# A change to a kernel

A Trainium2 kernel in Tile. Each change is traced through the code before it is run; then its result is given, and at the end why.

## The inputs

From the reference program:

~~~python
kernel_name = 'mk_conv_preact_d2_conv_nchw384_25aa02'
def setup_inputs(seed: int = 0):
    np.random.seed(seed)
    _w = jnp.asarray
    def _rec_inputs():
        import jax
        import jax.numpy as jnp
        _gk = jax.random.key(seed)
        x = -0.0001538 + 1 * jax.random.normal(jax.random.fold_in(_gk, 1), (4, 384, 64, 64), jnp.float32)
        return x
    x = _rec_inputs()
    def _L0_conv_setup():
        import jax, jax.numpy as jnp
        import numpy as np
        DIM = 384
        D_STATE = 16
        D_CONV = 4
        EXPAND = 2
        D_INNER = EXPAND * DIM
        DT_RANK = DIM // 16
        B_SZ, H_SP, W_SP = (4, 64, 64)
        def _silu(v):
            return v * jax.nn.sigmoid(v)
        key = jax.random.key(seed)
        ks = jax.random.split(key, 12)
        s = lambda k, shape, scale: jax.random.normal(k, shape, dtype=jnp.float32) * scale
        x = jax.random.normal(ks[0], (B_SZ, DIM, H_SP, W_SP), dtype=jnp.float32)
        inputs = {'x': x, 'ln_w': jnp.ones((DIM,), jnp.float32), 'ln_b': jnp.zeros((DIM,), jnp.float32), 'in_proj_w': s(ks[1], (2 * D_INNER, DIM), DIM ** (-0.5)), 'conv_w': s(ks[2], (D_INNER, 1, D_CONV), D_CONV ** (-0.5)), 'conv_b': s(ks[3], (D_INNER,), 0.02), 'x_proj_w': s(ks[4], (DT_RANK + 2 * D_STATE, D_INNER), D_INNER ** (-0.5)), 'dt_w': s(ks[5], (D_INNER, DT_RANK), DT_RANK ** (-0.5)), 'dt_b': s(ks[6], (D_INNER,), 0.5) - 4.0, 'A_log': jnp.log(jnp.broadcast_to(jnp.arange(1, D_STATE + 1, dtype=jnp.float32), (D_INNER, D_STATE))), 'D': jnp.ones((D_INNER,), jnp.float32), 'out_proj_w': s(ks[7], (DIM, D_INNER), D_INNER ** (-0.5))}
        return inputs
    _L0_conv_all = _L0_conv_setup()
    _L0_conv_in = {k: v for k, v in _L0_conv_all.items() if k in ('ln_w', 'ln_b', 'in_proj_w', 'conv_w', 'conv_b', 'x_proj_w', 'dt_w', 'dt_b', 'A_log', 'D', 'out_proj_w', )}
    del _L0_conv_all
    def _L1_conv_setup():
        import jax, jax.numpy as jnp
        import numpy as np
        K, P, S, HEADS = (3, 1, 2, 12)
        key = jax.random.key(seed)
        ks = jax.random.split(key, 6)
        B, C, H, W = (8, 384, 64, 64)
        k4h = K ** 4 * HEADS
        return {'x': jax.random.normal(ks[0], (B, C, H, W), jnp.float32), 'attn_w': jax.random.normal(ks[1], (k4h, C), jnp.float32) * 0.02, 'attn_b': jnp.zeros((k4h,), jnp.float32), 'conv_w': jax.random.normal(ks[2], (K * K * C, C), jnp.float32) * np.sqrt(2.0 / (K * K * C)), 'proj_w': jax.random.normal(ks[3], (C, C), jnp.float32) * 0.02, 'proj_b': jnp.zeros((C,), jnp.float32)}
    _L1_conv_all = _L1_conv_setup()
    _L1_conv_in = {k: v for k, v in _L1_conv_all.items() if k in ('attn_w', 'attn_b', 'conv_w', 'proj_w', 'proj_b', )}
    del _L1_conv_all
    return {
        "x": x,
        "L0_conv_ln_w": _L0_conv_in["ln_w"],
        "L0_conv_ln_b": _L0_conv_in["ln_b"],
        "L0_conv_in_proj_w": _L0_conv_in["in_proj_w"],
        "L0_conv_conv_w": _L0_conv_in["conv_w"],
        "L0_conv_conv_b": _L0_conv_in["conv_b"],
        "L0_conv_x_proj_w": _L0_conv_in["x_proj_w"],
        "L0_conv_dt_w": _L0_conv_in["dt_w"],
        "L0_conv_dt_b": _L0_conv_in["dt_b"],
        "L0_conv_A_log": _L0_conv_in["A_log"],
        "L0_conv_D": _L0_conv_in["D"],
        "L0_conv_out_proj_w": _L0_conv_in["out_proj_w"],
        "L1_conv_attn_w": _L1_conv_in["attn_w"],
        "L1_conv_attn_b": _L1_conv_in["attn_b"],
        "L1_conv_conv_w": _L1_conv_in["conv_w"],
        "L1_conv_proj_w": _L1_conv_in["proj_w"],
        "L1_conv_proj_b": _L1_conv_in["proj_b"],
    }
~~~

## The kernel

This version passes the check below. Parts that the changes do not touch are left out, as marked.

~~~python
import concourse.bass as bass
import concourse.tile as tile
from concourse import mybir
from concourse._compat import with_exitstack
F32 = mybir.dt.float32
AF = mybir.ActivationFunctionType
ALU = mybir.AluOpType
AX = mybir.AxisListType
P = 128
C = 384
NCB = C // P
DI = 768
NJ = DI // P
NS = 16
RK = 24
KC = 4
TM = 241
CG = 32
NQ = DI // CG
NG = NS // 4
# ... lines 21 to 81 stand in the diff
    lnb = load("lnb", [P, NCB])
    win = load("win", [P, NCB, 2 * DI])
    cw = load("cw", [P, NJ, KC])
# ... lines 85 to 93 stand in the diff
    wout = load("wout", [P, NJ, NCB, P])
    cdiag = wp.tile([P, NJ, KC, P], F32, tag="cdiag", name="cdiag")
# ... lines 96 to 324 stand in the diff
    B, _, H, W = out.shape
    NR = 4
    NW = W // 2
    NT = H // (2 * NR)
    ROWS = 2 * NR + 1
    NA = HEADS * KK * KK
    NH = NA // 2
    scale = float(HD) ** -0.5
    _, ident, _, _ = consts
    wp = ctx.enter_context(tc.tile_pool(name="wp1", bufs=1))
    io = ctx.enter_context(tc.tile_pool(name="io1", bufs=2))
    act = ctx.enter_context(tc.tile_pool(name="act1", bufs=2))
    pa = ctx.enter_context(tc.tile_pool(name="pa", bufs=1, space=bass.MemoryType.PSUM))
    pv = ctx.enter_context(tc.tile_pool(name="pv", bufs=2, space=bass.MemoryType.PSUM))
    pt = ctx.enter_context(tc.tile_pool(name="pt", bufs=2, space=bass.MemoryType.PSUM))
    po = ctx.enter_context(tc.tile_pool(name="po", bufs=2, space=bass.MemoryType.PSUM))
    def load(name, shape):
        t = wp.tile(shape, F32, tag=name, name=name)
        nc.sync.dma_start(t, w[name])
        return t
    wa = load("wa", [P, NCB, NA])
    ab = load("ab", [1, NA])
    wv = load("wv", [P, NCB, KK, C])
    wpr = load("wpr", [P, NCB, NCB, P])
    pb = load("pb", [P, NCB])
    ones = wp.tile([1, P], F32, tag="ones", name="ones")
    nc.gpsimd.memset(ones, 1.0)
    nc.vector.tensor_scalar_mul(wa, wa, 0.25)
    carry = None
    for b in range(B):
        for t in range(NT):
            first, last = t == 0, t == NT - 1
            lo = 1 if first else 0
            xr = io.tile([P, NCB, ROWS, W], F32, tag="xr", name="xr")
            for cb in range(NCB):
                nc.sync.dma_start(
                    xr[:, cb, lo:, :],
                    x1[b, :, (2 * NR * t + lo - 1) * W : (2 * NR * t + ROWS - 1) * W].rearrange(
                        "(p cb) (r w) -> p cb r w", cb=NCB, w=W
                    )[:, cb],
                )
            xp = act.tile([P, 3, NCB, ROWS, NW], F32, tag="xp", name="xp")
            nc.gpsimd.memset(xp[:, 0, :, :, 0:1], 0.0)
            if first:
                nc.gpsimd.memset(xp[:, :, :, 0, :], 0.0)
            for kj in range(3):
                j0 = 1 if kj == 0 else 0
                w0 = 2 * j0 + kj - 1
                for odd in range(2):
                    r0 = 1 if odd else 2 * lo
                    i0 = NR + 1 if odd else lo
                    i1 = ROWS if odd else NR + 1
                    nc.scalar.activation(
                        xp[:, kj, :, i0:i1, j0:],
                        xr[:, :, r0:ROWS:2, w0 : W - 2 + kj : 2],
                        AF.Identity,
                        bias=bi1[:, b : b + 1],
                        scale=sc1[:, b : b + 1],
                    )
            xf = xp.rearrange("p kj cb r w -> p kj cb (r w)")
            def pixel(q):
                ki, kj = divmod(q, 3)
                row = (0, NR + 1, 1)[ki]
                return xf[:, kj, :, row * NW : (row + NR) * NW]
            t2 = act.tile([P, NCB, NR * NW], F32, tag="t2", name="t2")
            t3 = act.tile([P, NCB, NR * NW], F32, tag="t3", name="t3")
            nc.vector.tensor_add(t2, pixel(4), pixel(5))
            nc.vector.tensor_add(t3, pixel(7), pixel(8))
            nc.vector.tensor_add(t2, t2, t3)
            psa = pa.tile([P, 2, 512], F32, tag="psa", name="psa")
            for h in range(2):
                nc.tensor.matmul(
                    psa[:, h, :NH], ones, ab[:, h * NH : (h + 1) * NH], start=True, stop=False
                )
                for cb in range(NCB):
                    nc.tensor.matmul(
                        psa[:, h, :NH],
                        t2[:, cb, :],
                        wa[:, cb, h * NH : (h + 1) * NH],
                        start=False,
                        stop=(cb == NCB - 1),
                    )
            at = act.tile([P, 2, NH // KK, KK], F32, tag="at", name="at")
            mx = act.tile([P, 2, NH // KK], F32, tag="mx", name="mx")
            for h in range(2):
                logits = psa[:, h, :NH].rearrange("p (a q) -> p a q", q=KK)
                nc.vector.reduce_max(mx[:, h, :], logits, AX.X)
                nc.vector.tensor_sub(
                    at[:, h], logits, mx[:, h, :].unsqueeze(2).to_broadcast([P, NH // KK, KK])
                )
            nc.scalar.activation(at, at, AF.Exp, scale=scale)
            rs = act.tile([P, 2, NH // KK], F32, tag="rs", name="rs1")
            nc.vector.reduce_sum(rs, at, AX.X)
            nc.vector.reciprocal(rs, rs)
            nc.vector.tensor_mul(at, at, rs.unsqueeze(3).to_broadcast([P, 2, NH // KK, KK]))
            a4 = at.rearrange("p h a q -> p (h a q)").rearrange("p (n o q) -> p n o q", n=HEADS, q=KK)
            acc = act.tile([P, KK, C], F32, tag="acc", name="acc")
            for q in range(KK):
                pix = pixel(q)
                psv = pv.tile([P, C], F32, tag="psv", name="psv")
# ... lines 425 to 432 left out
                prod = acc if q == 0 else act.tile([P, KK, C], F32, tag="prod", name="prod", bufs=3)
                nc.vector.tensor_mul(
                    prod.rearrange("p o (n d) -> p n o d", d=HD),
                    a4[:, :, :, q : q + 1].to_broadcast([P, HEADS, KK, HD]),
                    psv.rearrange("p (n d) -> p n d", d=HD).unsqueeze(2).to_broadcast([P, HEADS, KK, HD]),
# ... lines 438 to 442 left out
            if first:
# ... lines 444 to 447 left out
            for o in range(KK):
                ki, kj = divmod(o, 3)
                pst = pt.tile([P, NCB, P], F32, tag="pst", name="pst")
                for cb in range(NCB):
                    nc.tensor.transpose(pst[:, cb, :], acc[:, o, cb * P : (cb + 1) * P], ident)
                dst = fold[:, :, ki : ki + 2 * NR - 1 : 2, kj : kj + W - 1 : 2]
                nc.vector.tensor_add(dst, dst, pst.rearrange("p cb (r w) -> p cb r w", w=NW))
            carry = fold
            ot = io.tile([P, NCB, ROWS, W], F32, tag="ot", name="ot")
            spans = [(lo, 2 * NR)] + ([(2 * NR, ROWS)] if last else [])
            for r0, r1 in spans:
                n = (r1 - r0) * W
                for cb in range(NCB):
                    pso = po.tile([P, 512], F32, tag="pso", name="pso")
                    for cc in range(NCB):
                        nc.tensor.matmul(
                            pso[:, :n],
                            wpr[:, cc, cb, :],
                            fold[:, cc, r0:r1, 1 : W + 1],
                            start=(cc == 0),
                            stop=(cc == NCB - 1),
                        )
                    nc.vector.scalar_tensor_tensor(
                        ot[:, cb, r0:r1, :],
                        pso[:, :n].rearrange("p (r w) -> p r w", w=W),
                        pb[:, cb : cb + 1],
                        xr[:, cb, r0:r1, :],
                        ALU.add,
                        ALU.add,
                    )
            hi = spans[-1][1]
            y0 = 2 * NR * t - 1
            for cb in range(NCB):
                nc.sync.dma_start(
                    out[b].rearrange("(p cb) h w -> p cb h w", cb=NCB)[:, cb, y0 + lo : y0 + hi, :],
                    ot[:, cb, lo:hi, :],
                )
@with_exitstack
def layers(ctx, tc, w, out):
    nc = tc.nc
    x = w["x"]
    B, _, H, W = x.shape
    dram = ctx.enter_context(tc.tile_pool(name="dram", bufs=1, space=bass.MemoryType.DRAM))
    cp = ctx.enter_context(tc.tile_pool(name="cp", bufs=1))
    x1 = dram.tile([B, C, H * W], F32, tag="x1", name="x1")
    blk12 = cp.tile([P, P], F32, tag="blk12", name="blk12")
    nc.sync.dma_start(blk12, w["blk12"])
    ident = cp.tile([P, P], F32, tag="ident", name="ident")
    nc.sync.dma_start(ident, w["ident"])
    eps = cp.tile([P, 1], F32, tag="eps", name="eps")
    nc.gpsimd.memset(eps, 1e-5)
    one = cp.tile([P, 1], F32, tag="one", name="one")
    nc.gpsimd.memset(one, 1.0)
    sc1 = cp.tile([P, B], F32, tag="sc1", name="sc1")
    bi1 = cp.tile([P, B], F32, tag="bi1", name="bi1")
    consts = (blk12, ident, eps, one)
    mamba_layer(tc, x.rearrange("b c h w -> b c (h w)"), w, x1, sc1, bi1, consts)
    outlook_layer(tc, x1, w, out, sc1, bi1, consts)
def layouts(inputs):
    import numpy as np
    g = {k: np.asarray(v) for k, v in inputs.items()}
    c = np.ascontiguousarray
    def inner(v):
        v = v.reshape(NJ, P, *v.shape[1:])
        return c(np.swapaxes(v, 0, 1))
    a = {}
    a["x"] = c(g["x"])
    a["lnw"] = c(g["L0_conv_ln_w"].reshape(P, NCB))
    a["lnb"] = c(g["L0_conv_ln_b"].reshape(P, NCB))
    a["win"] = c(g["L0_conv_in_proj_w"].T.reshape(P, NCB, 2 * DI))
    a["cw"] = inner(g["L0_conv_conv_w"].reshape(DI, KC))
    a["cbias"] = inner(g["L0_conv_conv_b"])
    wx = g["L0_conv_x_proj_w"]
    a["wx"] = inner(np.concatenate([wx[RK:], wx[:RK]], 0).T)
    a["wdt"] = c(g["L0_conv_dt_w"].T)
    a["dtb"] = inner(g["L0_conv_dt_b"])
    a["alog"] = c(
        g["L0_conv_A_log"].reshape(NQ, CG, NG, 4).transpose(3, 1, 0, 2).reshape(P, NQ, NG)
    )
    a["dvec"] = inner(g["L0_conv_D"])
    a["wout"] = c(inner(g["L0_conv_out_proj_w"].T).reshape(P, NJ, P, NCB).transpose(0, 1, 3, 2))
    a["wa"] = c(g["L1_conv_attn_w"].T.reshape(P, NCB, -1))
    a["ab"] = c(g["L1_conv_attn_b"].reshape(1, -1))
    a["wv"] = c(g["L1_conv_conv_w"].reshape(KK, C, C).transpose(2, 0, 1).reshape(P, NCB, KK, C))
    wpr = g["L1_conv_proj_w"].T.reshape(NCB, P, P, NCB)
    a["wpr"] = c(wpr.transpose(1, 0, 3, 2))
    a["pb"] = c(g["L1_conv_proj_b"].reshape(P, NCB))
    f = np.float32
    a["ident"] = np.eye(P, dtype=f)
    a["avg"] = np.full((P, P), 1.0 / C, f)
# ... lines 538 to 546 stand in the diff
    import concourse.bacc as bacc
    from concourse.bass_utils import run_bass_kernel_spmd
    arrays = {f"in_{k}": v for k, v in layouts(inputs).items()}
    nc = bacc.Bacc("TRN2", target_bir_lowering=False, num_devices=1)
    w = {
        k[3:]: nc.dram_tensor(k, v.shape, F32, kind="ExternalInput").ap() for k, v in arrays.items()
    }
    out = nc.dram_tensor("out", arrays["in_x"].shape, F32, kind="ExternalOutput").ap()
    with tile.TileContext(nc) as tc:
        layers(tc, w, out)
    r = run_bass_kernel_spmd(nc, [arrays], core_ids=[0])
    return r.results[0]["out"]
~~~

## The check

Each version is built for the chip and then run in the instruction-level simulator with its race detector on. The run must end, and the outputs must be finite and agree with the reference within bounds. A version can fail by a data race, a semaphore race, a deadlock, NaN or inf, wrong values, a read of memory that it has not written, or a refusal by the build. The simulator fills memory that was never written with NaN and refuses most reads of bytes that still belong to an earlier tile. Tile gives a tile its slot at its first write; tiles of one tag take their slots in the order in which the code first writes them, while other ready work may be reordered; a deadlock over slots is found when the kernel is built.

## Change 1, to the kernel above

~~~diff
--- before.py
+++ after.py
@@ -21,61 +21,82 @@
 HEADS = 12
 HD = C // HEADS
 KK = 9
-def group_norm_coeffs(nc, small, psum, blk12, eps, mv, sc, bi):
+class InOrder:
+    def __init__(self, tc, engine):
+        self.tc = tc
+        self.engine = engine
+    def __getattr__(self, name):
+        issue = getattr(self.engine, name)
+        def call(*args, **kwargs):
+            return self.tc.keep_in_program_order(issue(*args, **kwargs))
+        return call
+def group_norm_coeffs(pe, ve, gp, small, psum, blk12, mhalf, mv, sc, bi):
     pm = psum.tile([P, 2, TM], F32, tag="mm", name="pm")
     for cb in range(NCB):
-        nc.tensor.matmul(pm[:, 0, 0:1], blk12, mv[:, cb, 0:1], start=(cb == 0), stop=(cb == NCB - 1))
+        pe.matmul(pm[:, 0, 0:1], blk12, mv[:, cb, 0:1], start=(cb == 0), stop=(cb == NCB - 1))
     mg = small.tile([P, 1], F32, tag="mg", name="mg")
-    nc.vector.tensor_copy(mg, pm[:, 0, 0:1])
+    ve.tensor_copy(mg, pm[:, 0, 0:1])
     dev = small.tile([P, NCB], F32, tag="dev", name="dev")
-    nc.vector.tensor_scalar(dev, mv[:, :, 0], mg, None, ALU.subtract)
-    nc.vector.tensor_mul(dev, dev, dev)
-    nc.vector.tensor_add(dev, dev, mv[:, :, 1])
+    ve.tensor_scalar(dev, mv[:, :, 0], mg, None, ALU.subtract)
+    ve.tensor_mul(dev, dev, dev)
+    ve.tensor_add(dev, dev, mv[:, :, 1])
     pv = psum.tile([P, 2, TM], F32, tag="mm", name="pv")
     for cb in range(NCB):
-        nc.tensor.matmul(pv[:, 0, 0:1], blk12, dev[:, cb : cb + 1], start=(cb == 0), stop=(cb == NCB - 1))
-    sd = small.tile([P, 1], F32, tag="sd", name="sd")
-    nc.scalar.activation(sd, pv[:, 0, 0:1], AF.Sqrt, bias=eps)
-    nc.vector.reciprocal(sc, sd)
-    nc.vector.scalar_tensor_tensor(bi, mg, -1.0, sc, ALU.mult, ALU.mult)
+        pe.matmul(pv[:, 0, 0:1], blk12, dev[:, cb : cb + 1], start=(cb == 0), stop=(cb == NCB - 1))
+    ve.tensor_scalar_add(sc, pv[:, 0, 0:1], 1e-5)
+    gp.tensor_tensor(sc, sc, mhalf, ALU.pow)
+    ve.scalar_tensor_tensor(bi, mg, -1.0, sc, ALU.mult, ALU.mult)
 @with_exitstack
 def mamba_layer(ctx, tc, x, w, x1, sc1, bi1, consts):
     nc = tc.nc
     B, _, L = x.shape
     blk12, ident, eps, one = consts
+    pe, ve, ae, gp, sp = (
+        InOrder(tc, e) for e in (nc.tensor, nc.vector, nc.scalar, nc.gpsimd, nc.sync)
+    )
     wp = ctx.enter_context(tc.tile_pool(name="wp", bufs=1))
     small = ctx.enter_context(tc.tile_pool(name="small", bufs=2))
-    io = ctx.enter_context(tc.tile_pool(name="io", bufs=4))
+    io = ctx.enter_context(tc.tile_pool(name="io", bufs=3))
     front = ctx.enter_context(tc.tile_pool(name="front", bufs=1))
     cross = ctx.enter_context(tc.tile_pool(name="cross", bufs=2))
     rep = ctx.enter_context(tc.tile_pool(name="rep", bufs=3))
     scan = ctx.enter_context(tc.tile_pool(name="scan", bufs=5))
     dram = ctx.enter_context(tc.tile_pool(name="dscr", bufs=3, space=bass.MemoryType.DRAM))
     pmm = ctx.enter_context(tc.tile_pool(name="pmm", bufs=2, space=bass.MemoryType.PSUM))
-    prx = ctx.enter_context(tc.tile_pool(name="prx", bufs=1, space=bass.MemoryType.PSUM))
+    pbb = ctx.enter_context(tc.tile_pool(name="pbb", bufs=1, space=bass.MemoryType.PSUM))
     pda = ctx.enter_context(tc.tile_pool(name="pda", bufs=1, space=bass.MemoryType.PSUM))
     py = ctx.enter_context(tc.tile_pool(name="py", bufs=1, space=bass.MemoryType.PSUM))
-    def load(name, shape, engine=nc.sync):
+    def load(name, shape):
         t = wp.tile(shape, F32, tag=name, name=name)
-        engine.dma_start(t, w[name])
+        sp.dma_start(t, w[name])
         return t
+    mhalf = wp.tile([P, 1], F32, tag="mhalf", name="mhalf")
+    gp.memset(mhalf, -0.5)
+    XT = 256
+    NX = L // XT
     coeffs = {}
-    XT = 256
-    def x_stats(b):
-        st = small.tile([P, NCB, L // XT, 6], F32, tag="xst", name="xst", bufs=1)
-        for i in range(L // XT):
-            xs = io.tile([P, NCB, XT], F32, tag="xt", name="xs")
-            nc.sync.dma_start(xs, x[b, :, i * XT : (i + 1) * XT].rearrange("(p cb) l -> p cb l", cb=NCB))
-            for cb in range(NCB):
-                nc.vector.bn_stats(st[:, cb, i, :], xs[:, cb, :])
+    xstats = {}
+    def x_load(b, i):
+        if i == 0:
+            xstats[b] = small.tile([P, NCB, NX, 6], F32, tag="xst", name="xst", bufs=1)
+        xs = io.tile([P, NCB, XT], F32, tag="xt", name="xs")
+        sp.dma_start(xs, x[b, :, i * XT : (i + 1) * XT].rearrange("(p cb) l -> p cb l", cb=NCB))
+        return xs
+    def x_stat(b, i, xs):
+        st = xstats[b]
+        for cb in range(NCB):
+            ve.bn_stats(st[:, cb, i, :], xs[:, cb, :])
+    def x_coeffs(b):
         mv = small.tile([P, NCB, 2], F32, tag="mv", name="mv")
         for cb in range(NCB):
-            nc.vector.bn_aggr(mv[:, cb, :], st[:, cb].rearrange("p a s -> p (a s)"))
+            ve.bn_aggr(mv[:, cb, :], xstats[b][:, cb].rearrange("p a s -> p (a s)"))
         sc = small.tile([P, 1], F32, tag="sc0", name="sc0")
         bi = small.tile([P, 1], F32, tag="bi0", name="bi0")
-        group_norm_coeffs(nc, small, pmm, blk12, eps, mv, sc, bi)
+        group_norm_coeffs(pe, ve, gp, small, pmm, blk12, mhalf, mv, sc, bi)
         coeffs[b] = (sc, bi)
-    x_stats(0)
+    for i in range(NX):
+        x_stat(0, i, x_load(0, i))
+    x_coeffs(0)
     avg = load("avg", [P, P])
     onesc = load("onesc", [P, 1])
     lnw = load("lnw", [P, NCB])
@@ -85,9 +106,8 @@
     cbias = load("cbias", [P, NJ])
     wx = load("wx", [P, NJ, 2 * NS + RK])
     wdt = wp.tile([2 * NS + RK, DI], F32, tag="wdt", name="wdt")
-    nc.sync.dma_start(wdt[2 * NS :, :], w["wdt"])
+    sp.dma_start(wdt[2 * NS :, :], w["wdt"])
     dtb = load("dtb", [P, NJ])
-    erep = load("erep", [P, 4, P])
     ssum = load("ssum", [P, CG])
     alog = load("alog", [P, NQ, NG])
     dvec = load("dvec", [P, NJ])
@@ -96,229 +116,369 @@
     ddiag = wp.tile([P, NJ, P], F32, tag="ddiag", name="ddiag")
     for j in range(NJ):
         for k in range(KC):
-            nc.gpsimd.tensor_scalar(cdiag[:, j, k, :], ident, cw[:, j, k : k + 1], None, ALU.mult)
-        nc.gpsimd.tensor_scalar(ddiag[:, j, :], ident, dvec[:, j : j + 1], None, ALU.mult)
+            gp.tensor_scalar(cdiag[:, j, k, :], ident, cw[:, j, k : k + 1], None, ALU.mult)
+        gp.tensor_scalar(ddiag[:, j, :], ident, dvec[:, j : j + 1], None, ALU.mult)
     aneg = wp.tile([P, NQ, NG], F32, tag="aneg", name="aneg")
-    nc.scalar.activation(aneg, alog, AF.Exp)
-    nc.vector.tensor_scalar_mul(aneg, aneg, -1.0)
-    mhalf = wp.tile([P, 1], F32, tag="mhalf", name="mhalf")
-    nc.gpsimd.memset(mhalf, -0.5)
+    ae.activation(aneg, alog, AF.Exp)
+    ve.tensor_scalar_mul(aneg, aneg, -1.0)
+    chunks = [(b, ci, t0, min(TM, L - t0)) for b in range(B) for ci, t0 in enumerate(range(0, L, TM))]
+    NC = -(-L // TM)
+    NU = NQ // 2
     halo = {}
-    def front_part(b, t0, t):
-        sc, bi = coeffs[b]
-        xt = io.tile([P, NCB, XT], F32, tag="xt", name="xt")
-        nc.sync.dma_start(xt[:, :, :t], x[b, :, t0 : t0 + t].rearrange("(p cb) l -> p cb l", cb=NCB))
-        u = front.tile([P, NCB, TM], F32, tag="u", name="u")
-        nc.scalar.activation(u[:, :, :t], xt[:, :, :t], AF.Identity, bias=bi, scale=sc)
-        ps = pmm.tile([P, 2, TM], F32, tag="mm", name="ps_ln")
+    class Chunk:
+        pass
+    live = {}
+    def f_load(c):
+        c.xt = io.tile([P, NCB, XT], F32, tag="xt", name="xt")
+        sp.dma_start(
+            c.xt[:, :, : c.t], x[c.b, :, c.t0 : c.t0 + c.t].rearrange("(p cb) l -> p cb l", cb=NCB)
+        )
+    def f_norm(c):
+        t = c.t
+        sc, bi = coeffs[c.b]
+        c.u = u = front.tile([P, NCB, TM], F32, tag="u", name="u")
+        ae.activation(u[:, :, :t], c.xt[:, :, :t], AF.Identity, bias=bi, scale=sc)
+        c.ps = pmm.tile([P, 2, TM], F32, tag="mm", name="ps_ln")
         for cb in range(NCB):
-            nc.tensor.matmul(ps[:, 0, :t], avg, u[:, cb, :t], start=(cb == 0), stop=(cb == NCB - 1))
-        nc.vector.tensor_sub(u[:, :, :t], u[:, :, :t], ps[:, 0:1, :t].to_broadcast([P, NCB, t]))
-        sq = front.tile([P, NCB, TM], F32, tag="sq", name="sq")
-        nc.scalar.activation(sq[:, :, :t], u[:, :, :t], AF.Square)
-        half = (t + 1) // 2
-        spans = [(0, half), (half, t - half)]
+            pe.matmul(c.ps[:, 0, :t], avg, u[:, cb, :t], start=(cb == 0), stop=(cb == NCB - 1))
+    def f_center(c):
+        t, u = c.t, c.u
+        ve.tensor_sub(u[:, :, :t], u[:, :, :t], c.ps[:, 0:1, :t].to_broadcast([P, NCB, t]))
+        c.sq = front.tile([P, NCB, TM], F32, tag="sq", name="sq")
+        ae.activation(c.sq[:, :, :t], u[:, :, :t], AF.Square)
+    def f_var(c):
+        half = (c.t + 1) // 2
+        c.spans = [(0, half), (half, c.t - half)]
         pv = pmm.tile([P, 2, TM], F32, tag="mm", name="ps_var")
-        vs = front.tile([P, 2], F32, tag="vs", name="vs")
-        for i, (k0, n) in enumerate(spans):
+        for i, (k0, n) in enumerate(c.spans):
             for cb in range(NCB):
-                nc.tensor.matmul(
-                    pv[:n, 0, i : i + 1], sq[:, cb, k0 : k0 + n], onesc, start=(cb == 0), stop=(cb == NCB - 1)
-                )
-            nc.vector.tensor_scalar_add(vs[:n, i : i + 1], pv[:n, 0, i : i + 1], 1e-5)
-            nc.gpsimd.tensor_tensor(vs[:n, i : i + 1], vs[:n, i : i + 1], mhalf[:n], ALU.pow)
-        pr = pmm.tile([P, 2, TM], F32, tag="mm", name="ps_rs")
-        for i, (k0, n) in enumerate(spans):
-            nc.tensor.matmul(
-                pr[:, 0, k0 : k0 + n],
-                vs[:n, i : i + 1].to_broadcast([n, P]),
+                pe.matmul(
+                    pv[:n, i, 0:1], c.sq[:, cb, k0 : k0 + n], onesc, start=(cb == 0), stop=(cb == NCB - 1)
+                )
+        c.vs = front.tile([P, 2], F32, tag="vs", name="vs")
+        for i, (k0, n) in enumerate(c.spans):
+            ve.tensor_scalar_add(c.vs[:n, i : i + 1], pv[:n, i, 0:1], 1e-5)
+    def f_root(c):
+        for i, (k0, n) in enumerate(c.spans):
+            gp.tensor_tensor(c.vs[:n, i : i + 1], c.vs[:n, i : i + 1], mhalf[:n], ALU.pow)
+        c.ps = pmm.tile([P, 2, TM], F32, tag="mm", name="ps_rs")
+        for i, (k0, n) in enumerate(c.spans):
+            pe.matmul(
+                c.ps[:, 0, k0 : k0 + n],
+                c.vs[:n, i : i + 1].to_broadcast([n, P]),
                 ident[:n, :n],
                 start=True,
                 stop=True,
             )
-        nc.vector.tensor_mul(u[:, :, :t], u[:, :, :t], pr[:, 0:1, :t].to_broadcast([P, NCB, t]))
+    def f_scale(c):
+        t, u = c.t, c.u
+        ve.tensor_mul(u[:, :, :t], u[:, :, :t], c.ps[:, 0:1, :t].to_broadcast([P, NCB, t]))
         for cb in range(NCB):
-            nc.scalar.activation(
+            ae.activation(
                 u[:, cb, :t], u[:, cb, :t], AF.Identity, bias=lnb[:, cb : cb + 1], scale=lnw[:, cb : cb + 1]
             )
-        def project(jj):
-            pp = pmm.tile([P, 2, TM], F32, tag="mm", name="ps_in")
-            for h in range(2):
-                for cb in range(NCB):
-                    nc.tensor.matmul(
-                        pp[:, h, :t],
-                        win[:, cb, (2 * jj + h) * P : (2 * jj + h + 1) * P],
-                        u[:, cb, :t],
-                        start=(cb == 0),
-                        stop=(cb == NCB - 1),
-                    )
-            return pp
-        xb = front.tile([P, NJ, KC - 1 + TM], F32, tag="xb", name="xb")
-        if t0 == 0:
-            nc.vector.memset(xb[:, :, 0 : KC - 1], 0.0)
-        else:
-            nc.scalar.copy(xb[:, :, 0 : KC - 1], halo[b])
-        for jj in range(NJ // 2):
-            pp = project(jj)
-            nc.scalar.copy(xb[:, 2 * jj : 2 * jj + 2, KC - 1 : KC - 1 + t], pp[:, :, :t])
-        if t0 + t < L:
-            halo[b] = small.tile([P, NJ, KC - 1], F32, tag="halo", name="halo")
-            nc.scalar.copy(halo[b], xb[:, :, t : t + KC - 1])
-        xc = cross.tile([P, NJ, TM], F32, tag="xc", name="xc")
-        for jj in range(NJ // 2):
-            pp = pmm.tile([P, 2, TM], F32, tag="mm", name="ps_cv")
-            for h in range(2):
-                j = 2 * jj + h
-                for k in range(KC):
-                    nc.tensor.matmul(
-                        pp[:, h, :t], cdiag[:, j, k, :], xb[:, j, k : k + t], start=(k == 0), stop=(k == KC - 1)
-                    )
-                nc.scalar.activation(xc[:, j, :t], pp[:, h, :t], AF.Identity, bias=cbias[:, j : j + 1])
-        zs = cross.tile([P, NJ, TM], F32, tag="zs", name="zs")
-        for jj in range(NJ // 2):
-            pp = project(NJ // 2 + jj)
-            nc.scalar.copy(zs[:, 2 * jj : 2 * jj + 2, :t], pp[:, :, :t])
-        nc.scalar.activation(xc[:, :, :t], xc[:, :, :t], AF.Silu)
-        nc.scalar.activation(zs[:, :, :t], zs[:, :, :t], AF.Silu)
+    def project(c, jj, dst):
+        t = c.t
+        pp = pmm.tile([P, 2, TM], F32, tag="mm", name="ps_in")
+        for h in range(2):
+            for cb in range(NCB):
+                pe.matmul(
+                    pp[:, h, :t],
+                    win[:, cb, (2 * jj + h) * P : (2 * jj + h + 1) * P],
+                    c.u[:, cb, :t],
+                    start=(cb == 0),
+                    stop=(cb == NCB - 1),
+                )
+        ae.copy(dst, pp[:, :, :t])
+    def f_x(c, jj):
+        t = c.t
+        if jj == 0:
+            c.xb = front.tile([P, NJ, KC - 1 + TM], F32, tag="xb", name="xb")
+            if c.t0 == 0:
+                ve.memset(c.xb[:, :, 0 : KC - 1], 0.0)
+            else:
+                ae.copy(c.xb[:, :, 0 : KC - 1], halo[c.b])
+        project(c, jj, c.xb[:, 2 * jj : 2 * jj + 2, KC - 1 : KC - 1 + t])
+        if jj == NJ // 2 - 1 and c.t0 + t < L:
+            halo[c.b] = small.tile([P, NJ, KC - 1], F32, tag="halo", name="halo")
+            ae.copy(halo[c.b], c.xb[:, :, t : t + KC - 1])
+    def f_conv(c, jj):
+        t = c.t
+        if jj == 0:
+            c.xc = cross.tile([P, NJ, TM], F32, tag="xc", name="xc", bufs=3)
+        pp = pmm.tile([P, 2, TM], F32, tag="mm", name="ps_cv")
+        for h in range(2):
+            j = 2 * jj + h
+            for k in range(KC):
+                pe.matmul(
+                    pp[:, h, :t], cdiag[:, j, k, :], c.xb[:, j, k : k + t], start=(k == 0), stop=(k == KC - 1)
+                )
+        for h in range(2):
+            j = 2 * jj + h
+            ae.activation(c.xc[:, j, :t], pp[:, h, :t], AF.Identity, bias=cbias[:, j : j + 1])
+    def f_z(c, jj):
+        if jj == 0:
+            c.zs = cross.tile([P, NJ, TM], F32, tag="zs", name="zs")
+        project(c, NJ // 2 + jj, c.zs[:, 2 * jj : 2 * jj + 2, : c.t])
+    def f_gates(c):
+        t = c.t
+        ae.activation(c.xc[:, :, :t], c.xc[:, :, :t], AF.Silu)
+        ae.activation(c.zs[:, :, :t], c.zs[:, :, :t], AF.Silu)
+    def f_bc(c):
+        t = c.t
         px = pmm.tile([P, 2, TM], F32, tag="mm", name="ps_xd")
         for j in range(NJ):
-            nc.tensor.matmul(
-                px[: 2 * NS + RK, 0, :t], wx[:, j, :], xc[:, j, :t], start=(j == 0), stop=(j == NJ - 1)
+            pe.matmul(
+                px[: 2 * NS + RK, 0, :t], wx[:, j, :], c.xc[:, j, :t], start=(j == 0), stop=(j == NJ - 1)
             )
-        xd = front.tile([2 * NS + RK, TM], F32, tag="xd", name="xd", bufs=2)
-        nc.scalar.copy(xd[:, :t], px[: 2 * NS + RK, 0, :t])
+        c.xd = front.tile([2 * NS + RK, TM], F32, tag="xd", name="xd")
+        ae.copy(c.xd[:, :t], px[: 2 * NS + RK, 0, :t])
         bcd = dram.tile([2, NG, 4, TM], F32, tag="bcd", name="bcd")
-        nc.sync.dma_start(bcd[:, :, :, :t].rearrange("k g r t -> (k g r) t"), xd[: 2 * NS, :t])
-        bc = []
-        for k in range(2):
-            m = cross.tile([P, NG, TM], F32, tag=f"bc{k}", name=f"bc{k}")
-            for r in range(4):
-                nc.sync.dma_start(
-                    m[CG * r : CG * (r + 1), :, :t], bcd[k, :, r, :t].unsqueeze(0).to_broadcast([CG, NG, t])
-                )
-            bc.append(m)
-        dt = front.tile([P, NJ, TM], F32, tag="dt", name="dt")
+        sp.dma_start(bcd[:, :, :, :t].rearrange("k g r t -> (k g r) t"), c.xd[: 2 * NS, :t])
+        c.bcd = bcd
+    def f_dt(c):
+        t = c.t
+        c.dt = front.tile([P, NJ, TM], F32, tag="dt", name="dt")
         for jj in range(NJ // 2):
             pp = pmm.tile([P, 2, TM], F32, tag="mm", name="ps_dt")
             for h in range(2):
                 j = 2 * jj + h
-                nc.tensor.matmul(
-                    pp[:, h, :t], wdt[2 * NS :, j * P : (j + 1) * P], xd[2 * NS :, :t], start=True, stop=True
-                )
-                nc.scalar.activation(dt[:, j, :t], pp[:, h, :t], AF.Identity, bias=dtb[:, j : j + 1])
-        nc.scalar.activation(dt[:, :, :t], dt[:, :, :t], AF.Softplus)
-        dtx = cross.tile([P, NJ, TM], F32, tag="dtx", name="dtx")
-        nc.vector.tensor_mul(dtx[:, :, :t], dt[:, :, :t], xc[:, :, :t])
-        dtd = dram.tile([NJ, P, TM], F32, tag="dtd", name="dtd")
-        nc.sync.dma_start(dtd[:, :, :t].rearrange("j p t -> p j t"), dt[:, :, :t])
-        dxd = dram.tile([NJ, P, TM], F32, tag="dxd", name="dxd")
-        nc.sync.dma_start(dxd[:, :, :t].rearrange("j p t -> p j t"), dtx[:, :, :t])
-        return xc, zs, dtx, bc, dtd, dxd
+                pe.matmul(
+                    pp[:, h, :t], wdt[2 * NS :, j * P : (j + 1) * P], c.xd[2 * NS :, :t], start=True, stop=True
+                )
+            for h in range(2):
+                j = 2 * jj + h
+                ae.activation(c.dt[:, j, :t], pp[:, h, :t], AF.Identity, bias=dtb[:, j : j + 1])
+        c.bc = []
+        for k in range(2):
+            m = cross.tile([P, NG, TM], F32, tag=f"bc{k}", name=f"bc{k}")
+            for r in range(4):
+                sp.dma_start(
+                    m[CG * r : CG * (r + 1), :, :t], c.bcd[k, :, r, :t].unsqueeze(0).to_broadcast([CG, NG, t])
+                )
+            c.bc.append(m)
+    def f_softplus(c):
+        t = c.t
+        ae.activation(c.dt[:, :, :t], c.dt[:, :, :t], AF.Softplus)
+        c.dtd = dram.tile([NJ, P, TM], F32, tag="dtd", name="dtd")
+        sp.dma_start(c.dtd[:, :, :t].rearrange("j p t -> p j t"), c.dt[:, :, :t])
+    def f_dtx(c):
+        t = c.t
+        dtx = front.tile([P, NJ, TM], F32, tag="dtx", name="dtx")
+        ve.tensor_mul(dtx[:, :, :t], c.dt[:, :, :t], c.xc[:, :, :t])
+        c.dxd = dram.tile([NJ, P, TM], F32, tag="dxd", name="dxd")
+        sp.dma_start(c.dxd[:, :, :t].rearrange("j p t -> p j t"), dtx[:, :, :t])
+    plan = {
+        0: [f_load],
+        1: [f_norm],
+        2: [f_center],
+        3: [f_var],
+        4: [f_root],
+        5: [f_scale],
+        6: [lambda c: f_x(c, 0)],
+        7: [lambda c: f_x(c, 1)],
+        8: [lambda c: f_x(c, 2)],
+        9: [lambda c: f_conv(c, 0)],
+        10: [lambda c: f_conv(c, 1)],
+        11: [lambda c: f_conv(c, 2)],
+        12: [lambda c: f_z(c, 0)],
+        13: [lambda c: f_z(c, 1)],
+        14: [lambda c: f_z(c, 2), f_gates],
+        15: [f_bc],
+        16: [f_dt],
+        17: [f_softplus, f_dtx],
+    }
+    def front_parts(s):
+        for k in (s // NU + 1, s // NU + 2):
+            if 0 <= k < len(chunks):
+                for part in plan.get(s - NU * (k - 2), []):
+                    if k not in live:
+                        c = live[k] = Chunk()
+                        c.b, c.ci, c.t0, c.t = chunks[k]
+                    part(live[k])
     das = [pda.tile([P, NG * (1 + TM)], F32, tag=f"da{i}", name=f"da{i}") for i in range(2)]
-    turn = [0, None]
+    zeroed = [None, None]
+    bp = pbb.tile([P, 2, TM], F32, tag="bp", name="bp")
+    ND = NG // 2
+    units = {}
     states = {}
-    def scan_part(b, t0, t, parts, st1, ci):
-        xc, zs, dtx, (bb, cc), dtd, dxd = parts
-        seg = 1 + t
-        if turn[1] != t:
-            for d in das:
-                nc.vector.memset(d[:, : NG * seg].rearrange("p (g s) -> p g s", s=seg)[:, :, 0:1], 0.0)
-            turn[1] = t
-        if t0 == 0:
-            states[b] = small.tile([P, NQ, NG], F32, tag="st", name="st")
-            nc.vector.memset(states[b], 0.0)
-        st = states[b]
-        xr = io.tile([P, NCB, XT], F32, tag="xr", name="xr", bufs=2)
-        nc.sync.dma_start(xr[:, :, :t], x[b, :, t0 : t0 + t].rearrange("(p cb) l -> p cb l", cb=NCB))
-        for j in range(NJ):
+    sums = {}
+    class Unit:
+        def __init__(self, n):
+            k, m = divmod(n, NU)
+            self.c = live[k]
+            self.t = self.c.t
+            self.seg = 1 + self.t
+            self.j, h = divmod(m, 2)
+            self.i0 = 2 * h
+            self.q0 = 4 * self.j + self.i0
+            self.first = h == 0
+    def unit(n):
+        if not 0 <= n < NU * len(chunks):
+            return None
+        if n not in units:
+            units[n] = Unit(n)
+        return units[n]
+    def s_fetch(n):
+        u, u2 = unit(n), unit(n + 1)
+        c, t = u.c, u.t
+        u.dtr = u2.dtr = rep.tile([P, 4, TM], F32, tag="dtr", name="dtr")
+        u.dxr = u2.dxr = rep.tile([P, 4, TM], F32, tag="dxr", name="dxr")
+        for m, d in ((u.dxr, c.dxd), (u.dtr, c.dtd)):
+            for r in range(4):
+                sp.dma_start(
+                    m[CG * r : CG * (r + 1), :, :t], d[u.j, :, :t].rearrange("(i c) t -> c i t", c=CG)
+                )
+    def s_inputs(u):
+        c, t = u.c, u.t
+        if c.t0 == 0 and u.q0 == 0:
+            states[c.b] = small.tile([P, NQ, NG], F32, tag="st", name="st")
+            ve.memset(states[c.b], 0.0)
+        u.st = states[c.b]
+        u.h = scan.tile([P, 2 * NG * (1 + TM)], F32, tag="h", name="h")
+        u.h4 = u.h[:, : 2 * NG * u.seg].rearrange("p (k g s) -> p k g s", k=2, g=NG)
+        ae.copy(u.h4[:, :, :, 0:1], u.st[:, u.q0 : u.q0 + 2, :].unsqueeze(3))
+        gp.tensor_mul(
+            u.h4[:, :, ND:, 1:],
+            u.dxr[:, u.i0 : u.i0 + 2, :t].unsqueeze(2).to_broadcast([P, 2, NG - ND, t]),
+            c.bc[0][:, ND:, :t].unsqueeze(1).to_broadcast([P, 2, NG - ND, t]),
+        )
+    def s_inputs2(u):
+        t = u.t
+        ve.tensor_mul(
+            u.h4[:, :, :ND, 1:],
+            u.dxr[:, u.i0 : u.i0 + 2, :t].unsqueeze(2).to_broadcast([P, 2, ND, t]),
+            bp[:, :, :t].unsqueeze(1).to_broadcast([P, 2, ND, t]),
+        )
+    def s_decay(u, k):
+        da, seg = das[k], u.seg
+        if zeroed[k] != seg:
+            ve.memset(da[:, : NG * seg].rearrange("p (g s) -> p g s", s=seg)[:, :, 0:1], 0.0)
+            zeroed[k] = seg
+        for g in range(NG):
+            ae.activation(
+                da[:, g * seg + 1 : (g + 1) * seg],
+                u.dtr[:, u.i0 + k, : u.t],
+                AF.Exp,
+                scale=aneg[:, u.q0 + k, g : g + 1],
+            )
+    def s_scan(u, k):
+        hk = u.h[:, k * NG * u.seg : (k + 1) * NG * u.seg]
+        ve.tensor_tensor_scan(hk, das[k][:, : NG * u.seg], hk, 0.0, ALU.mult, ALU.add)
+    def s_save(u):
+        ae.copy(u.st[:, u.q0 : u.q0 + 2, :].unsqueeze(3), u.h4[:, :, :, u.t : u.t + 1])
+    def s_outputs(u):
+        gp.tensor_mul(
+            u.h4[:, :, :, 1:], u.h4[:, :, :, 1:], u.c.bc[1][:, :, : u.t].unsqueeze(1).to_broadcast([P, 2, NG, u.t])
+        )
+    def s_sum(u):
+        c, t = u.c, u.t
+        if u.first:
             y = py.tile([P, TM], F32, tag="y", name="y")
-            nc.tensor.matmul(y[:, :t], ddiag[:, j, :], xc[:, j, :t], start=True, stop=False, skip_group_check=True)
-            dtr = rep.tile([P, 4, TM], F32, tag="dtr", name="dtr")
-            dxr = rep.tile([P, 4, TM], F32, tag="dxr", name="dxr")
-            for m, d in ((dtr, dtd), (dxr, dxd)):
-                for r in range(4):
-                    nc.sync.dma_start(
-                        m[CG * r : CG * (r + 1), :, :t], d[j, :, :t].rearrange("(i c) t -> c i t", c=CG)
-                    )
-            for i0 in range(0, 4, 2):
-                q0 = 4 * j + i0
-                rx = prx.tile([P, 2, TM], F32, tag="rx", name="rx")
-                for k in range(2):
-                    nc.tensor.matmul(rx[:, k, :t], erep[:, i0 + k, :], dtx[:, j, :t], start=True, stop=True)
-                h = scan.tile([P, 2 * NG * (1 + TM)], F32, tag="h", name="h")
-                h4 = h[:, : 2 * NG * seg].rearrange("p (k g s) -> p k g s", k=2, g=NG)
-                nc.scalar.copy(h4[:, :, :, 0:1], st[:, q0 : q0 + 2, :].unsqueeze(3))
-                nd = NG // 2
-                nc.gpsimd.tensor_mul(
-                    h4[:, :, nd:, 1:],
-                    dxr[:, i0 : i0 + 2, :t].unsqueeze(2).to_broadcast([P, 2, NG - nd, t]),
-                    bb[:, nd:, :t].unsqueeze(1).to_broadcast([P, 2, NG - nd, t]),
-                )
-                nc.vector.tensor_mul(
-                    h4[:, :, :nd, 1:],
-                    rx[:, :, :t].unsqueeze(2).to_broadcast([P, 2, nd, t]),
-                    bb[:, :nd, :t].unsqueeze(1).to_broadcast([P, 2, nd, t]),
-                )
-                for k in range(2):
-                    da = das[turn[0] % 2]
-                    turn[0] += 1
-                    for g in range(NG):
-                        nc.scalar.activation(
-                            da[:, g * seg + 1 : (g + 1) * seg],
-                            dtr[:, i0 + k, :t],
-                            AF.Exp,
-                            scale=aneg[:, q0 + k, g : g + 1],
-                        )
-                    hk = h[:, k * NG * seg : (k + 1) * NG * seg]
-                    nc.vector.tensor_tensor_scan(hk, da[:, : NG * seg], hk, 0.0, ALU.mult, ALU.add)
-                nc.scalar.copy(st[:, q0 : q0 + 2, :].unsqueeze(3), h4[:, :, :, t : t + 1])
-                nc.gpsimd.tensor_mul(
-                    h4[:, :, :, 1:], h4[:, :, :, 1:], cc[:, :, :t].unsqueeze(1).to_broadcast([P, 2, NG, t])
-                )
-                for g in range(NG):
-                    for k in range(2):
-                        i = i0 + k
-                        nc.tensor.matmul(
-                            y[CG * i : CG * (i + 1), :t],
-                            ssum,
-                            h4[:, k, g, 1:],
-                            start=False,
-                            stop=(g == NG - 1),
-                            skip_group_check=True,
-                        )
-            nc.vector.tensor_mul(zs[:, j, :t], y[:, :t], zs[:, j, :t])
-        for c0 in range(0, NCB, 2):
-            n = min(2, NCB - c0)
-            po = pmm.tile([P, 2, TM], F32, tag="mm", name="ps_out")
-            for i in range(n):
-                for j in range(NJ):
-                    nc.tensor.matmul(
-                        po[:, i, :t], wout[:, j, c0 + i, :], zs[:, j, :t], start=(j == 0), stop=(j == NJ - 1)
-                    )
-            nc.vector.tensor_add(xr[:, c0 : c0 + n, :t], xr[:, c0 : c0 + n, :t], po[:, :n, :t])
+            sums[0] = y
+            pe.matmul(y[:, :t], ddiag[:, u.j, :], c.xc[:, u.j, :t], start=True, stop=False, skip_group_check=True)
+        y = sums[0]
+        for g in range(NG):
+            for k in range(2):
+                i = u.i0 + k
+                pe.matmul(
+                    y[CG * i : CG * (i + 1), :t],
+                    ssum,
+                    u.h4[:, k, g, 1:],
+                    start=False,
+                    stop=(g == NG - 1),
+                    skip_group_check=True,
+                )
+        u.y = y
+    def s_gate(u):
+        c, t = u.c, u.t
+        ve.tensor_mul(c.zs[:, u.j, :t], u.y[:, :t], c.zs[:, u.j, :t])
+    st1 = {}
+    def e_load(c):
+        c.xr = io.tile([P, NCB, XT], F32, tag="xr", name="xr", bufs=2)
+        sp.dma_start(
+            c.xr[:, :, : c.t], x[c.b, :, c.t0 : c.t0 + c.t].rearrange("(p cb) l -> p cb l", cb=NCB)
+        )
+    def e_project(c, c0):
+        t = c.t
+        n = min(2, NCB - c0)
+        po = pmm.tile([P, 2, TM], F32, tag="mm", name="ps_out")
+        for i in range(n):
+            for j in range(NJ):
+                pe.matmul(
+                    po[:, i, :t], wout[:, j, c0 + i, :], c.zs[:, j, :t], start=(j == 0), stop=(j == NJ - 1)
+                )
+        c.po = po
+    def e_add(c, c0):
+        t = c.t
+        n = min(2, NCB - c0)
+        ve.tensor_add(c.xr[:, c0 : c0 + n, :t], c.xr[:, c0 : c0 + n, :t], c.po[:, :n, :t])
+    def e_store(c):
+        t = c.t
+        if c.ci == 0:
+            st1[c.b] = small.tile([P, NCB, NC, 6], F32, tag="st1", name="st1")
         for cb in range(NCB):
-            nc.vector.bn_stats(st1[:, cb, ci, :], xr[:, cb, :t])
-        nc.sync.dma_start(x1[b, :, t0 : t0 + t].rearrange("(p cb) l -> p cb l", cb=NCB), xr[:, :, :t])
-    chunks = [(t0, min(TM, L - t0)) for t0 in range(0, L, TM)]
-    steps = [(b, ci, *c) for b in range(B) for ci, c in enumerate(chunks)]
-    st1 = None
-    parts = front_part(0, *chunks[0])
-    for i, (b, ci, t0, t) in enumerate(steps):
-        if ci == 0:
-            st1 = small.tile([P, NCB, len(chunks), 6], F32, tag="st1", name="st1", bufs=1)
-        if ci == 1 and b + 1 < B:
-            x_stats(b + 1)
-        following = None
-        if i + 1 < len(steps):
-            nb, _, n0, n = steps[i + 1]
-            following = front_part(nb, n0, n)
-        scan_part(b, t0, t, parts, st1, ci)
-        parts = following
-        if t0 + t == L:
+            ve.bn_stats(st1[c.b][:, cb, c.ci, :], c.xr[:, cb, :t])
+        sp.dma_start(x1[c.b, :, c.t0 : c.t0 + t].rearrange("(p cb) l -> p cb l", cb=NCB), c.xr[:, :, :t])
+        if c.t0 + t == L:
+            b = c.b
             mv = small.tile([P, NCB, 2], F32, tag="mv", name="mv1")
             for cb in range(NCB):
-                nc.vector.bn_aggr(mv[:, cb, :], st1[:, cb].rearrange("p a s -> p (a s)"))
-            group_norm_coeffs(nc, small, pmm, blk12, eps, mv, sc1[:, b : b + 1], bi1[:, b : b + 1])
+                ve.bn_aggr(mv[:, cb, :], st1[b][:, cb].rearrange("p a s -> p (a s)"))
+            group_norm_coeffs(pe, ve, gp, small, pmm, blk12, mhalf, mv, sc1[:, b : b + 1], bi1[:, b : b + 1])
+    pending = {}
+    last = NU * len(chunks)
+    for s in range(-2 * NU, last + NU):
+        k, m = divmod(s, NU)
+        if 0 <= k < len(chunks) and m == 2:
+            e_load(live[k])
+        if m % 2 == 0 and unit(s + 4) is not None:
+            s_fetch(s + 4)
+        if (u := unit(s + 1)) is not None:
+            s_inputs2(u)
+        if m == NU - 2 and 0 <= k + 1 < len(chunks):
+            c = live[k + 1]
+            ae.copy(bp[:, :, : c.t], c.bc[0][:, :ND, : c.t])
+        if (u := unit(s - 3)) is not None and not u.first:
+            s_gate(u)
+        for i in range(2):
+            if (u := unit(s)) is not None:
+                s_scan(u, i)
+                if i == 1:
+                    s_save(u)
+            if (u := unit(s + 1)) is not None:
+                s_decay(u, i)
+        if (u := unit(s - 1)) is not None:
+            s_outputs(u)
+        if (u := unit(s + 2)) is not None:
+            s_inputs(u)
+        u = unit(s - 2)
+        if u is not None and not u.first:
+            s_sum(u)
+        front_parts(s)
+        e = k - 1
+        if 0 <= e < len(chunks):
+            c = live[e]
+            if m == 4:
+                e_project(c, 0)
+            if m == 5:
+                e_add(c, 0)
+                e_project(c, 2)
+            if m == 6:
+                e_add(c, 2)
+                e_store(c)
+        if u is not None and u.first:
+            s_sum(u)
+        if 0 <= k < len(chunks):
+            b, ci = chunks[k][:2]
+            if b + 1 < B:
+                if ci < NX // 2:
+                    if m in (1, 7):
+                        pending[b + 1] = x_load(b + 1, 2 * ci + m // 7)
+                    if m in (4, 10):
+                        x_stat(b + 1, 2 * ci + m // 10, pending[b + 1])
+                elif ci == NX // 2 and m == 0:
+                    x_coeffs(b + 1)
 @with_exitstack
 def outlook_layer(ctx, tc, x1, w, out, sc1, bi1, consts):
     nc = tc.nc
@@ -538,9 +698,6 @@
     a["blk12"] = np.kron(np.eye(P // 4, dtype=f), np.full((4, 4), 1.0 / 12.0, f)).astype(f)
     a["onesc"] = np.full((P, 1), 1.0 / C, f)
     r = np.arange(P)
-    a["erep"] = c(
-        np.stack([(r[:, None] == CG * i + r[None, :] % CG).astype(f) for i in range(4)], 1)
-    )
     a["ssum"] = (r[:, None] % CG == np.arange(CG)[None, :]).astype(f)
     return a
 def kernel(**inputs):
~~~

### Trace

1. The diff, in order.
- `InOrder` wraps every engine and passes each instruction to `tc.keep_in_program_order`.
- `group_norm_coeffs` drops the ScalarE `Sqrt` for an add of 1e-5 on VectorE and a GpSimd `pow` with `mhalf`.
- Pools: `io` goes from 4 to 3 bufs. `prx` (`rx`) is replaced by `pbb` (`bp`).
- `x_stats` is split into `x_load`, `x_stat` and `x_coeffs`.
- `erep` goes, in the load and in `layouts`.
- `front_part` is cut into parts keyed 0 to 17 in `plan`, with state in `Chunk`. `xc` gets bufs=3, `dtx` moves to `front`, and `xd` gets one buffer.
- `scan_part` becomes `s_*` functions per unit and `e_*` functions per chunk, driven by one loop over `s`. `st1` gets two buffers.

2. Coefficients. `pv` is read by VectorE into `sc`, and GpSimd then sees only SBUF operands (`sc`, `mhalf`). `gp.memset(mhalf, -0.5)` comes before the first call. The result is (var + 1e-5)^-0.5, the same value as the old reciprocal of the root. This closes.

3. Space. SBUF per partition:
- `xt` −3072, `erep` −2048, `xd` −964.
- `dtx` goes from two buffers to one, −5784; `xc` +5784.
- `st1` +1224 (3·17·6·4).

The sum falls. PSUM: `mm` takes 2 banks, `bp` 1928 bytes takes 1, the two `da` tiles at 4·242·4 = 3872 bytes take 2 each, and `y` takes 1. That is eight banks, which fits.

4. `bp`. It is copied when `m == 10`, for chunk k+1. Unit 0 reads it in `s_inputs2` at s=-1, and the copy is at s=-2. The last unit of chunk 0, n=11, reads it at s=10, and that call stands above the copy at s=10. Each VectorE multiply has one PSUM input. The order is right.

5. Unit timing. `s_fetch(n)` runs at s=n-4, `s_inputs` at n-2, `s_inputs2` at n-1, scan at n, `s_outputs` at n+1, and `s_sum` at n+2. `h` lives from n-2 to n+2, and unit n+5 first writes at n+3, so five slots suffice. The `dtr` pair fetched at n-4 is last read at s=n by unit n+1's decay. The fourth pair comes at n+2, so three slots suffice. `y` has one slot: the gate of the odd unit comes before the next `s_sum` of a first unit in the same step. These close.

6. Front timing. `front_parts(s)` takes k = s//12+1 and s//12+2 with key s-12(k-2). Chunk k therefore runs key p at s = 12(k-2)+p. Chunk 0 runs keys 0 to 17 at s=-24 to -7, and chunk 1 runs keys 0 to 17 at s=-12 to 5. Two chunks overlap on keys 12 to 17 of the older and 0 to 5 of the younger. Single-buffer `front` tiles must be tested on that overlap.
- `sq`: keys 2 to 3, no overlap.
- `xb`: keys 6 to 11, no overlap.
- `xd`: keys 15 to 16; `dt`: keys 16 to 17; `dtx`: key 17. The next write of each is 12 steps later.
- `u`: first write at key 1 in `f_norm`. It is read by `project`, which `f_z(c, 2)` calls at key 14 with `c.u[:, cb, :t]`.

7. Does `u` of chunk 1 get its one slot? `front` has bufs=1 and tag `u` has no override. At s=-12, chunk 0 issues `f_z(c,0)` and chunk 1 issues `f_load`. At s=-11, chunk 0 issues `f_z(c,1)`. Chunk 1 then issues `f_norm`, whose `ae.activation(u[:, :, :t], ...)` is the first write of the new `u`, followed by the matmuls of `avg` on it. At s=-10, chunk 0 issues `f_z(c,2)`, three more `win` matmuls per half that read chunk 0's `u`.

The new `u` needs chunk 0's `u` released, and that release depends on all its readers, `f_z(c,2)` included. The PE stream places the `avg` matmuls of chunk 1, which need the new `u`, before the matmuls of `f_z(c,2)`. Thus the activation waits for `f_z(c,2)`, `f_z(c,2)` sits behind the `avg` matmuls, and those wait for the activation. That is a cycle.

8. Could a reordering avoid it? `InOrder` asks for program order on every engine through `tc.keep_in_program_order`, whose body is not printed. Suppose that it did nothing. Tag `mm` is first written in code order: `ps_in` of f_z(0), `ps_in` of f_z(1), `ps_ln` of chunk 1, then `ps_in` of f_z(2). The last cannot be first written before `ps_ln`, and `ps_ln` needs the new `u`. The same cycle stands through the tag order alone, so the unseen helper does not decide it.

9. The `cross` tiles. `bc` of chunk k is written at 12k-8, and chunk k-2 last reads at 12k-12, so two slots suffice. `xc` of chunk k starts at 12k-15, while chunk k-2 is read until 12k-12, and the third slot covers this.

`zs` has two slots. Chunk 2 first writes at s=12 (`f_z(c,0)`), with slots held by chunks 0 and 1. Chunk 0's `zs` is gated until s=14 and read by `e_project(c, 2)` at s=17 (e=0, m=5). `ae.copy` into `zs` of chunk 2 must wait for that. The PE project matmuls of s=12 and 13 fill both `mm` slots, whose only readers are copies into the waiting `zs`. `e_project` needs a later `mm` tile. This is a second cycle, of the same kind, met later.

10. Remaining places, briefly. `halo` of chunk k is written at key 8 and read at key 6 of the next chunk, 10 steps later, with two slots. `xstats` is single but `x_coeffs(b+1)` runs at ci=8, and the next batch's first write comes at a later ci=0. `e_load` and `e_store` use `xr` at m=2 and at m=6 one chunk later; the third load, at m=2 twelve steps after the second, comes after chunk e's store at m=6 only for the chunk before that. With chunks 0, 1, 2 loading at 2, 14, 26 and the store of 0 at 18, two slots suffice. `ps_ln` and `po` each cross one step with at most one other live `mm` tile.

11. Forecast. The new code is legal in operands and space, and its unit pipeline closes. The overlap of adjacent chunks needs two slots of `u` and has one, and needs three of `zs` and has two. The `u` cycle is met first, at s=-11, on every schedule that the tag order allows, and a slot deadlock is found while building. No value is computed before that.

Verdict before the run: it deadlocks (chance of passing: 3 in 100).

### Result

The version deadlocked.

~~~text
DeadlockException: Deadlock detected!
Tile u_389 (needed by I-390, InstActivation from kernel.py::31) is waiting for a slot of tag 'u' (without tag= or offset=, a tile's tag is its name) of pool 'front' (bufs=1); all of that tag's slots are held by u_280.
If the tiles on a line above must be live at the same time, raise bufs= for their tag or give some of them another tag.
  line 712, in kernel: with tile.TileContext(nc) as tc:
~~~

## Trying a fix

Step 7 found this fault: `u_389`, first written by the ScalarE activation I-390 in `f_norm` of chunk 1, waits for `u_280`, chunk 0's `u`, which `f_z(c, 2)` still reads. The `front` pool has `bufs=1`. Step 9's `zs` cycle is mended too, with a third slot.

~~~diff
--- before.py
+++ after.py
@@ -137,5 +137,5 @@
         t = c.t
         sc, bi = coeffs[c.b]
-        c.u = u = front.tile([P, NCB, TM], F32, tag="u", name="u")
+        c.u = u = front.tile([P, NCB, TM], F32, tag="u", name="u", bufs=2)
         ae.activation(u[:, :, :t], c.xt[:, :, :t], AF.Identity, bias=bi, scale=sc)
         c.ps = pmm.tile([P, 2, TM], F32, tag="mm", name="ps_ln")
@@ -219,5 +219,5 @@
     def f_z(c, jj):
         if jj == 0:
-            c.zs = cross.tile([P, NJ, TM], F32, tag="zs", name="zs")
+            c.zs = cross.tile([P, NJ, TM], F32, tag="zs", name="zs", bufs=3)
         project(c, NJ // 2 + jj, c.zs[:, 2 * jj : 2 * jj + 2, : c.t])
     def f_gates(c):
~~~

`u` lives from key 1 to 14, and the second next chunk writes it at key 25, so two slots close. `zs` of chunk k lives from s=12k-12 to 12k+17, and chunk k+3 starts at 12k+24. The slots add 2892 and 5784 bytes, 3816 above the passing kernel, for about 205 of 208 KiB. The main risks are that space and a race within the new schedule. Chance of passing: 82 in 100.

The patched version passed the check.

The run confirms the two hunks together. The `u` slot is also borne out by the message, while the `zs` slot was not tested alone and rests on the count. The patch cures the fault: each tag gets storage for the chunks live at once, and the overlap stays. It gives up 8676 bytes, which leaves SBUF 3808 bytes above the passing kernel before padding, not 3816, since the removed tag `sd` also frees its two slots of 4 bytes. The patched version was not run on a chip.

## Why change 1 failed

The rule is that a tile's first write waits for every reader of the tile whose slot it takes, so no such reader may depend on that write. It comes from a pool's slots being shared by tag. Before the change, `front_part` issued every reader of one chunk's `u` before the next chunk's first write, so one slot was enough. The same rule holds for `zs`, whose old readers run on into the next chunk's steps. The added slots are real storage, not silenced checks.

On a chip. The build stops while the instructions are being ordered, so no program exists and nothing reaches a chip.

The trace in hindsight. Step 7 decided it, since it named the tag, its single slot and the two chunks that compete for it. Step 8 showed that the order of tag `mm` closes the cycle even without the unprinted body of `keep_in_program_order`, so nothing rested on that body.

Step 3's listed SBUF terms sum to -3072 - 2048 - 964 - 5784 + 5784 + 1224 = -4860 bytes. The list misses the two slots of `sd`, which make it -4868 before padding and leave the step's conclusion as it was. PSUM is 2 + 1 + 4 + 1 = 8 banks. The `zs` fault of step 9 was not reached by the failing run, and the patched version gives that tag three slots. Its pass is consistent with the closures in steps 3 to 5 and 10.

To carry over. When a function is cut into parts so that adjacent chunks interleave, work out for each tile tag the step of its first write and of its last read, and compare the number of chunks live at once with the tag's `bufs`, along with the order of any PSUM tag that they share. In straight code like this kernel's, too few slots deadlock only where a reader or a later write of the old tile depends on the new tile's first write; otherwise that write just waits.
